# A change to a kernel

A Trainium2 kernel in raw Bass. Each change is traced through the code before it is run; then its result is given, and at the end why.

## The inputs

From the reference program:

~~~python
kernel_name = 'mk_gnn_resnorm_d1_gnn_r32_838e1e'
_drawn_inputs = setup_inputs
def setup_inputs(seed: int=0):
    np.random.seed(seed)
    _w = jnp.asarray
    def _rec_inputs():
        import jax
        import jax.numpy as jnp
        _gk = jax.random.key(seed)
        x = -0.0008691 + 1 * jax.random.normal(jax.random.fold_in(_gk, 1), (50000, 128), jnp.float32)
        src = jax.random.randint(jax.random.fold_in(_gk, 2), (25000,), 0, 50000, jnp.int32)
        dst = jnp.minimum((50000 * jax.random.uniform(jax.random.fold_in(_gk, 3), (25000,)) ** 2.0).astype(jnp.int32), 49999)
        _o = jnp.argsort(dst, stable=True)
        src = src[_o]
        dst = dst[_o]
        edge_attr_16 = -0.000191324 + 0.999809 * jax.random.normal(jax.random.fold_in(_gk, 11), (25000, 16), jnp.float32)
        return (x, src, dst, edge_attr_16)
    x, src, dst, edge_attr_16 = _rec_inputs()
    def _L0_gnn_setup():
        import jax, jax.numpy as jnp
        import numpy as np
        N_NODES = 10000
        N_EDGES = 10000
        IN_CH = 128
        LAYER = 128
        EDGE_DIM = 16
        def _edge_conv(x, src, dst, edge_attr, W, b, denom):
            msg = jnp.concatenate([x[src], edge_attr], axis=1) @ W + b
            s = jax.ops.segment_sum(msg, dst, num_segments=x.shape[0])
            return s / denom[:, None]
        key = jax.random.key(seed)
        ks = jax.random.split(key, 12)
        def w(k, shp):
            fan_in = shp[0]
            return jax.random.normal(k, shp, dtype=jnp.float32) / jnp.sqrt(jnp.float32(fan_in))
        return {'x': jax.random.normal(ks[0], (N_NODES, IN_CH), dtype=jnp.float32), 'edge_attr': jax.random.normal(ks[1], (N_EDGES, EDGE_DIM), dtype=jnp.float32), 'edge_index': jax.random.randint(ks[2], (2, N_EDGES), 0, N_NODES, dtype=jnp.int32), 'W0': w(ks[3], (IN_CH + EDGE_DIM, LAYER)), 'b0': jnp.zeros((LAYER,), jnp.float32), 'W1': w(ks[4], (LAYER + EDGE_DIM, LAYER)), 'b1': jnp.zeros((LAYER,), jnp.float32), 'W2': w(ks[5], (2 * LAYER + EDGE_DIM, LAYER)), 'b2': jnp.zeros((LAYER,), jnp.float32), 'W3': w(ks[6], (3 * LAYER + EDGE_DIM, LAYER)), 'b3': jnp.zeros((LAYER,), jnp.float32)}
    _L0_gnn_all = _L0_gnn_setup()
    _L0_gnn_in = {k: v for k, v in _L0_gnn_all.items() if k in ('W0', 'b0', 'W1', 'b1', 'W2', 'b2', 'W3', 'b3')}
    del _L0_gnn_all
    return {'x': x, 'src': src, 'dst': dst, 'edge_attr_16': edge_attr_16, 'L0_gnn_W0': _L0_gnn_in['W0'], 'L0_gnn_b0': _L0_gnn_in['b0'], 'L0_gnn_W1': _L0_gnn_in['W1'], 'L0_gnn_b1': _L0_gnn_in['b1'], 'L0_gnn_W2': _L0_gnn_in['W2'], 'L0_gnn_b2': _L0_gnn_in['b2'], 'L0_gnn_W3': _L0_gnn_in['W3'], 'L0_gnn_b3': _L0_gnn_in['b3']}
def setup_inputs(seed=0):
    import zlib
    import numpy as np
    out = dict(_drawn_inputs(seed))
    spreads = {'L0_gnn_b0': (0.0, 0.415),
     'L0_gnn_b1': (0.0, 0.477),
     'L0_gnn_b2': (0.0, 0.525),
     'L0_gnn_b3': (0.0, 0.1)}
    factors = {}
    for name, (base, spread) in spreads.items():
        noise = np.random.default_rng([zlib.crc32(name.encode()), seed]).standard_normal(out[name].shape)
        drawn = base * np.exp(spread * noise) if base else spread * noise
        out[name] = jnp.asarray(drawn.astype(out[name].dtype))
    for name, factor in factors.items():
        out[name] = (out[name] * factor).astype(out[name].dtype)
    return out
~~~

## The kernel

This version passes the check below. Parts that the changes do not touch are left out, as marked.

~~~python
import concourse.bass as bass
from concourse import mybir
from concourse.alu_op_type import AluOpType as ALU
from contextlib import ExitStack
P = 128
N, D, E, DE = 50000, 128, 25000, 16
T = (E + P - 1) // P
HALF = 7
BODY = 2 * HALF
IT = T // BODY
CT = 200
CG = 4
CW = CG * P
CIT = CT // (2 * CG)
NSEG = CT * P
WIN = 512
HI = (N + P - 1) // P
EW = DE + 4
EP = 3 * DE + 4
ES64 = 64
UNITS = T // HALF
EQ = 4
NQ = UNITS // EQ
WORDS = 49
FRONT, LAST = 4, 3
BLOCKS = ((0, 0), (0, 1), (0, 2), (1, 0), (1, 1), (2, 0))
EK = DE + 1
ES = len(BLOCKS) * EK
LR = 13
LCH = N // (P * LR)
LREST = N - LCH * LR * P
RING = 3
ZRING = 2
RUNITS = (0, 60, 66, 70, 76, 90, 110, 130, 160, CT)
LUNITS = (0, 20, 40, 50, 60, 70, 80, 110, 150, T)
NU = len(RUNITS) - 1
GS = 12
GN, GPK = CT // 2, 6
RB4 = 4
OHG = 6
W1 = D + 1
LROUND = (None, 8, 8, 8)
LSTAGE = (None, 4, 2)
def spread_chunks(n, places):
    return [(2 * i + 1) * places // (2 * n) for i in range(n)]
LPLACE = [None] + [spread_chunks(n, RUNITS[1] // 2) for n in LROUND[1:]]
SPLACE = [None] + [spread_chunks(n, LUNITS[1] // 2) for n in LSTAGE[1:]]
LNR = LROUND[1]
# ... lines 49 to 54 stand in the diff
LOOK_UNIT, EDGE_UNIT = 6, 13
SPAN = LR * P
ZROWS = 16
NZ = 2 * IT * P * ZROWS
PADROW = N + 176
SCH = T * P // 4
EARLY = 8
EPS = 1e-5
f32, bf16, f16 = mybir.dt.float32, mybir.dt.bfloat16, mybir.dt.float16
i32, u32 = mybir.dt.int32, mybir.dt.uint32
ACT = mybir.ActivationFunctionType
AX = mybir.AxisListType
def nested(e, count, u, end, body):
    if u < end:
        with e.If(count > u):
            body(u)
            nested(e, count, u + 1, end, body)
class Chain:
    def __init__(self, eng, sem):
        self.eng, self.sem, self.base, self.n = eng, sem, 0, 0
    def __call__(self, ins):
        self.n += 1
        ins.then_inc(self.sem, 1)
        self.eng.wait_ge(self.sem, self.base + self.n)
    def begin(self, ins):
        self.n += 1
        ins.then_inc(self.sem, 1)
    def sync(self):
        self.eng.wait_ge(self.sem, self.base + self.n)
    def loop(self, i, per):
        self.start, self.per = self.base + self.n, per
        self.base, self.n = i * per + self.start, 0
    def end(self, count):
        assert self.n == self.per, self.n
        self.base, self.n = count * self.per + self.start, 0
def gnn_kernel(nc, x, dst_t, prev_t, src_t, dst_rows, ea, wt, wr, vt, v3, part_of_block, unit_table, out):
    H = nc.dram_tensor("h_rows", [NSEG + 1, W1], f32).ap()
    TT = nc.dram_tensor("part_rows", [NSEG + 1, 4 * D], f32).ap()
    TT4 = TT.rearrange("r (f c) -> (r f) c", c=D)
    PL = nc.dram_tensor("listed_parts", [T * P, 2 * D], f32).ap()
    ZF = nc.dram_tensor("z_of_nodes", [NZ, D], f32).ap()
    SEA = nc.dram_tensor("sorted_features", [T * P, DE], f32).ap()
    SLD = nc.dram_tensor("src_low_rows", [T, P], f16).ap()
    SDT, SPT, SST = (nc.dram_tensor(f"sorted_{n}_t", [P * (T + 1), 1], i32).ap() for n in ("dst", "prev", "src"))
    with ExitStack() as ctx:
        sb = lambda n, s, d: ctx.enter_context(nc.sbuf_tensor(n, s, d))
        pb = lambda n: ctx.enter_context(nc.psum_tensor(n, [P, 512], f32))
        sem = lambda n: ctx.enter_context(nc.semaphore(n))
        UT = sb("UT", [P, NSEG], f32)
# ... lines 104 to 106 left out
        OH = ECS_[:, 0:OHG * 4 * P].rearrange("p (g j w) -> p g j w", g=OHG, j=2)
        G = sb("G", [P, BODY, W1 + 1], f32)
        SX = sb("SX", [P, 6 * 4 * D], f32)
        S = SX[:, 0:BODY * P].rearrange("p (j w) -> p j w", w=P)
# ... lines 111 to 113 left out
        LROWS = SX[:, 0:2 * LB * D].rearrange("p (b j c) -> p b j c", b=2, c=D)
        US = SX[:, BODY * P:BODY * P + 2 * CW]
        ET = sb("ET", [P, 2, CW], bf16)
        FAR = US[:, 0:HALF * P].rearrange("p (j w) -> p j w", w=P)
# ... lines 118 to 143 left out
        ut_ = sb("unit_table", [P, 5 * NU], f32)
# ... lines 145 to 168 left out
        shift = sb("shift", [P, RING, LR], f32)
        dev = sb("dev", [P, RING, 4, LR], f32)
        stat = sb("stat", [P, RING, LR, 6], f32)
        sd = sb("sd", [P, RING, LR], f32)
        rs = sb("rs", [P, RING, LR], f32)
# ... lines 174 to 177 left out
        first_blocks, second_bits = c0r[:, 0:CT // 2], c0r[:, CT // 2:CT]
# ... lines 179 to 203 left out
        SA = carve([BODY, 2 * P], bf16, 2)
        EF_START = at[0]
        EF = carve([2, EQ * HALF, DE], f32, 4)
        EB = carve([2, EQ * HALF, EP], bf16, 2)
        WEP = EF.rearrange("p b j w -> p (b j w)")[:, 0:6 * D].bitcast(bf16).rearrange("p (c w) -> p c w", w=4 * D)
        EB_END = at[0]
        LA = carve([2, HALF, P], f16, 2)
        OHW = carve([2, HALF, WORDS + 1], f16, 2)
        WI = carve([5, WORDS], i32, 4)
        WF = carve([3, WORDS], f32, 4)
        TAB = carve([2, WORDS], f16, 2)
        JUNK = LA.rearrange("p b j w -> p (b j w)")[:, 0:BODY * 2 * WORDS].rearrange("p (j w) -> p j w", w=2 * WORDS)
# ... lines 216 to 218 left out
        OS = carve([2, HALF * P], f16, 2)
# ... lines 220 to 225 left out
        ECS = carve([2 * CG, len(BLOCKS), EK], bf16, 2)
# ... lines 227 to 232 left out
        PARTS = slice(1, 4 * D + 1)
        at[0] = 0
        XL = carve([RING, LR * D], f32, 4)
        ZL = carve([ZRING, LR * D], f32, 4)
# ... lines 237 to 248 left out
        DB = UT[:, 0:T * P]
        SG = [pb("segp0"), pb("segp1")]
        LP = [pb("lp0"), pb("lp1")]
        TP, XB = pb("tp"), pb("xb")
        HP = [pb("hp0"), pb("hp1")]
        PBANK = HP + SG
        LPB = [h[:, :].bitcast(bf16) for h in LP]
        names = (
# ... lines 257 to 264 left out
            "ln_stat ln_sd shift_ready act_normed rest_in rest_done rest_out link_ln").split()
# ... lines 266 to 269 left out
        ones_built, group_summed, first_added, rest_copied = ([None] + [sem(f"{n}{k}") for k in (1, 2, 3)] for n in ("ones_built", "group_summed", "first_added", "rest_copied"))
# ... lines 271 to 278 left out
        ld_xz, st_o = ([sem(f"{n}{q}") for q in range(RING)] for n in ("ld_xz", "st_o"))
# ... lines 280 to 284 left out
        ut_rows = lambda q, w: UT[:, 2 * q * w:(2 * q + 2) * w].rearrange("p (j w) -> p j w", w=w)[:, :, 0:D]
        plrows = PL.rearrange("(b p) c -> p b c", p=P)
        RBANK = SG + HP
        LN_ROWS = LCH * SPAN
        xv = x[0:LN_ROWS, :].rearrange("(g p r) c -> g p (r c)", p=P, r=LR)
        zv = ZF[0:LN_ROWS, :].rearrange("(g p r) c -> g p (r c)", p=P, r=LR)
        zfill = ZF.rearrange("(g p q r) c -> g p q (r c)", p=P, q=ZROWS // CG, r=CG)
        ov = out[0:LN_ROWS, :].rearrange("(g p r) c -> g p (r c)", p=P, r=LR)
        one = lambda ap, g: ap[bass.ds(g, 1)]
        rows4 = lambda ap: ap.rearrange("o p j c -> (o p) j c")
        tile4 = lambda ap: ap.rearrange("p (j c) -> p j c", c=D)
        within = lambda value, most: nc.s_assert_within(value, 0, most, skip_runtime_bounds_check_because="a block or a row within its window, by the masks and the ranks it is packed from")
        def seg_steps(e):
            e.wait_ge(s["ec_ready"], 1)
            return e.value_load(counts[0:1, 0:1], min_val=1, max_val=CIT)
        def list_counts(e, which):
            e.wait_ge(s["list_ready"], 1)
            return [e.value_load(counts[0:1, c:c + 1], min_val=1, max_val=m) for c, m in which]
        UNITS_R, UNITS_L, GROUPS, PAIRS = (1, NU), (2, NU), (4, CT // 2), (5, T // 2)
        SCATTERS = HALF * 4 * 16
        def unsorted(e):
            e.wait_ge(s["order_known"], 1)
            return e.value_load(counts[0:1, 3:4], min_val=0, max_val=T * P)
        @block.sync
        def _(e):
# ... lines 310 to 335 left out
            e.dma_start(H[0:1, :], ZERO[0:1, 0:W1]).then_inc(s["zrow"], 16)
# ... lines 337 to 342 left out
            def load_features(q):
                b = q % 2
                rows = EF[:, b, :, :].rearrange("p (h j) w -> p h j w", h=EQ)
# ... lines 346 to 348 left out
                with e.If(bad > 0):
                    for h in range(EQ):
                        e.dma_start(rows[:, h, :, :], sea[q][:, h, :, :]).then_inc(ld_ea[b], 4 * (16 // EQ))
                with e.If(bad < 1):
                    for h in range(EQ):
                        e.dma_start(rows[:, h, :, :], eaq[q][:, h, :, :]).then_inc(ld_ea[b], 4 * (16 // EQ))
# ... lines 355 to 371 left out
            n_fill = e.value_load(counts[0:1, 0:1], min_val=1, max_val=CIT)
            for i in range(CIT):
                with e.If(n_fill <= i):
                    for b in (0, 1):
# ... lines 376 to 378 left out
                        e.dma_start(hrows[g], ZERO[:, 0:W1].unsqueeze(1).to_broadcast([P, CG, W1])).then_inc(s["zfill"], 16)
# ... lines 380 to 382 left out
            def store_products(i, b):
# ... lines 384 to 387 left out
                e.dma_start(rows4(one(hrows, g)), HS3[:, b, :, 0:W1]).then_inc(st_p[b], 16)
                e.dma_start(rows4(one(trows, g)), HS3[:, b, :, W1:W1 + 4 * D]).then_inc(st_p[b], 16)
# ... lines 390 to 393 left out
            n_e, n_l = list_counts(e, (UNITS_R, UNITS_L))
# ... lines 395 to 405 left out
            def load_chunk(c):
                b = c % RING
                if c >= RING:
                    e.wait_ge(st_o[b], 16 * (c // RING))
                e.dma_start(XL[:, b, :], xv[c]).then_inc(ld_xz[b], 16)
# ... lines 411 to 413 left out
            def chunk(c):
                if 1 <= c < LCH - 1:
                    load_chunk(c + 1)
            def round_chunks(k):
                for c in range(LROUND[k]):
                    chunk(LBASE[k] + c)
            def l_pairs(body, tail=None):
                def unit(u):
                    for q in range(LUNITS[u] // 2, LUNITS[u + 1] // 2):
                        body(q)
                    if tail:
                        tail(LUNITS[u + 1] // 2)
                unit(0)
                nested(e, n_l, 1, NU, unit)
            def store_rows(k, q):
                w, part = ((W1, 3), (D, 0))[k - 1]
                e.wait_ge(rows_made[k], q + 1)
                e.dma_start(lrows[:, 2 * q:2 * q + 2, part * D:(part + 1) * D], ut_rows(q, w)).then_inc(s["rows_out"], 16)
            def first_pair(q):
                for i, place in enumerate(SPLACE[1]):
                    if max(place - ADDLAG, 0) == q:
                        chunk(SBASE[1] + i)
# ... lines 436 to 448 left out
            def l_batches(part, here, done):
                def unit(u):
                    lo, hi = LUNITS[u] // LB, (LUNITS[u + 1] + LB - 1) // LB
                    for t in range(lo, hi):
                        done(t, min((t + 1) * LB, T) // 2)
                        if t + 2 < hi:
                            load_batch(t + 2, part, here)
                        for w in range(u + 1, NU):
                            if LUNITS[w] <= (t + 2) * LB < LUNITS[w + 1]:
                                with e.If(n_l > w):
                                    load_batch(t + 2, part, here)
                unit(0)
                nested(e, n_l, 1, NU, unit)
            def second_batch(t, end):
                for q in range(t * LB // 2, end):
                    store_rows(2, q)
                    if q in SPLACE[2]:
                        chunk(SBASE[2] + SPLACE[2].index(q))
# ... lines 467 to 487 left out
        def _(e):
# ... lines 489 to 512 left out
            last_node = e.snap(e.to_reg(N - 1))
            last_row = e.snap(e.to_reg(NSEG))
            last_sum = e.snap(e.to_reg(NZ - 1))
            last_part = e.snap(e.to_reg(4 * NSEG + 3))
            bad = unsorted(e)
            with e.If(bad > 0):
                with e.Fori(0, 2 * IT) as i:
# ... lines 520 to 522 left out
                    for j in range(HALF):
                        for dst_, rows_, w in ((SEA, SEF[:, j, :], 0), (SDT, SPAY[:, 0, j:j + 1], 1),
                                               (SST, SPAY[:, 1, j:j + 1], 1), (SPT, SPAY[:, 0, j:j + 1], 2)):
                            g.indirect_dma_start(dst_, bass.IndirectOffsetOnAxis(ap=SPOS[:, w, j:j + 1], axis=0), rows_, None,
# ... lines 527 to 540 left out
            for u in range(UNITS):
# ... lines 542 to 545 left out
                for j in range(HALF):
                    c = u * HALF + j
                    slot = c % BODY
                    g.indirect_dma_start(G[:, slot, 0:D], None, x, bass.IndirectOffsetOnAxis(ap=srci[:, c:c + 1].bitcast(u32), axis=0),
# ... lines 550 to 554 left out
            def scatter_step(i):
                    for b in (0, 1):
# ... lines 557 to 560 left out
                        for j in range(CG):
                            c = q * CG + j
                            g.indirect_dma_start(ZF, bass.IndirectOffsetOnAxis(ap=sum_rows[:, c:c + 1], axis=0), HS3[:, b, j, 3 * D + 1:4 * D + 1], None,
                                                 bounds_check=last_sum, oob_is_err=False).then_inc(scat[b], 16)
            nested(e, n_s, 0, CIT, scatter_step)
            n_e, n_l, n_q = list_counts(e, (UNITS_R, UNITS_L, PAIRS))
            e.wait_ge(s["zrow"], 32)
            n_z = e.value_load(counts[0:1, 6:7], min_val=0, max_val=CIT)
# ... lines 569 to 573 left out
            def gather_x(q):
# ... lines 575 to 578 left out
                for w in (0, 1):
                    b = 2 * q + w
                    g.indirect_dma_start(G[:, 2 * r + w, 0:D], None, x, bass.IndirectOffsetOnAxis(ap=node_x[:, b:b + 1], axis=0),
                                         bounds_check=last_node, oob_is_err=False).then_inc(x_here[r], 16)
            def round_(k, table, last):
                def unit(u):
                    for n in range(RUNITS[u], RUNITS[u + 1]):
                        if n >= GS:
                            e.wait_ge((first_added if k == 1 else group_summed)[k], (n - GS) // 2 + 1)
                        g.indirect_dma_start(G[:, n % GS, 0:W1 if k == 1 else D], None, table, bass.IndirectOffsetOnAxis(ap=take[k - 1][:, n:n + 1], axis=0),
                                             bounds_check=last, oob_is_err=False).then_inc(row_here[k][n % GS // 2], 16)
                unit(0)
                nested(e, n_e, 1, NU, unit)
            def gather_wide(q):
# ... lines 593 to 596 left out
                for w in (0, 1):
                    b = 2 * q + w
                    g.indirect_dma_start(wide_slot(r)[:, w, :], None, TT, bass.IndirectOffsetOnAxis(ap=wide_row[:, b:b + 1], axis=0),
                                         bounds_check=last_row, oob_is_err=False).then_inc(wide_here[r], 16)
            def l_units(unit):
                own = lambda u: unit(LUNITS[u] // 2, LUNITS[u + 1] // 2)
                own(0)
                nested(e, n_l, 1, NU, own)
            def first_rows(lo, hi):
                for q in range(lo, hi + XLAG):
                    if q < hi:
                        gather_wide(q)
                    if q - XLAG >= lo:
                        gather_x(q - XLAG)
                for q in range(hi - WRING, hi):
                    e.wait_ge(parts_out[q % WRING], 16 * (q // WRING + 1))
                e.sem_inc(s["pool_tick"], 1)
            def last_rows(lo, hi):
                for b in range(2 * lo, 2 * hi):
                    if b % LB == 0:
                        e.wait_ge(s["y_normed"], b // LB + 1)
                    g.indirect_dma_start(out, bass.IndirectOffsetOnAxis(ap=node_u[:, b:b + 1], axis=0), UT[:, b * D:(b + 1) * D], None,
# ... lines 619 to 630 left out
            for b in range(RING):
                e.wait_ge(st_o[b], 16 * (LCH // RING))
# ... lines 633 to 638 left out
        def _(e):
            a = nc.scalar
            win = [e.alloc_register(f"awin{j}") for j in range(BODY)]
# ... lines 642 to 644 left out
            def clear(lo, hi):
                return a.copy(UT[:, lo * CW:hi * CW].rearrange("p (c w) -> p c w", w=CW), ZERO[:, :].unsqueeze(1).to_broadcast([P, hi - lo, CW]))
# ... lines 647 to 651 left out
            a.copy(RB[:, 3 * D:4 * D], TP[:, 0:D]).then_inc(s["weights_in"], 1)
            e.wait_ge(s["weights_mm"], 2)
            a.copy(RB[:, 0:2 * D], HP[0][:, 0:2 * D]).then_inc(s["weights_in"], 1)
            e.wait_ge(s["weights_mm"], 3)
            a.copy(M[:, :], TP[:, 0:3 * D]).then_inc(s["weights_in"], 1)
            e.wait_ge(s["weights_mm"], 4)
            a.copy(WEF[0:ES, 0:3 * D], HP[1][0:ES, 0:3 * D]).then_inc(s["weights_in"], 1)
# ... lines 659 to 661 left out
            a.copy(srct[:, :], HP[0][0:T // 2, 0:2 * P]).then_inc(s["src_copied"], 1)
            def row_ones(u):
                rows = S[:, (u % 2) * HALF:(u % 2 + 1) * HALF, :]
# ... lines 665 to 668 left out
                for j in range(HALF):
                    c = u * HALF + j
                    last = a.activation(FAR[:, j, :], iota[:, 0:P], ACT.Abs, bias=rel[:, c:c + 1], scale=-1.0)
                last.then_inc(s["far"], 1)
                e.wait_ge(s["far"], u + 1)
                for lo, hi in ((0, FRONT), (FRONT, HALF)):
                    a.activation(rows[:, lo:hi, :], FAR[:, lo:hi, :], ACT.Relu, bias=unit1[:, 0:1], scale=-1.0).then_inc(s["row_built"], 1)
            def x_out(u):
                for q, lo in ((0, 0), (1, FRONT)):
                    a.load(win[0:1], s0r[0:1, u * HALF + lo:u * HALF + lo + 1])
                    w = a.snap(win[0], min_val=0, max_val=T * P - 1)
# ... lines 680 to 682 left out
                    first = UT[:, bass.ds(w, 1)]
                    a.activation(first, SG[q][:, 0:1], ACT.Identity, bias=first).then_inc(s["x_summed"], 1)
                    a.copy(UT[:, bass.ds(w + 1, CW - 1)], SG[q][:, 1:CW]).then_inc(s["x_summed"], 1)
                    a.copy(UT[:, bass.ds(w + CW, 1)], ZERO[:, 0:1]).then_inc(s["x_summed"], 1)
            clear_at = [*range(LOOK_UNIT), *range(EDGE_UNIT, EDGE_UNIT + IT - LOOK_UNIT)]
            def clear_sums(u):
                for q in (0, 1):
                    e.dma_start(zfill[2 * clear_at.index(u) + q], ZERO[:, :].unsqueeze(1).to_broadcast([P, ZROWS // CG, CW])).then_inc(s["cleared"], 16)
# ... lines 691 to 698 left out
            def edge_hi(i):
                e.wait_ge(s["et_mm"], i * 2 + 2)
                e.sem_inc(s["act_tick"], 1)
                a.copy(ECS[:, :, 0:3, :], ECv[:, bass.ds(i * 2 * CG, 2 * CG), 0:EK].unsqueeze(2).to_broadcast([P, 2 * CG, 3, EK])).then_inc(s["es_hi"], 1)
            def edge_mid(i):
                e.wait_ge(s["es_rest"], i + 1)
                a.copy(ECS[:, :, 3:5, :], ECR[:, :, :].unsqueeze(2).to_broadcast([P, 2 * CG, 2, EK])).then_inc(s["es_mid"], 1)
            def edge_cols(g):
# ... lines 707 to 709 left out
                    e.wait_ge(s["p_mm"], g * 4 + 4)
                a.copy(ET[0:ES, b, :], LPB[b][0:ES, 0:CW]).then_inc(s["et_copied"], 1)
            edge_hi(0)
            edge_mid(0)
            for g in (0, 1):
                edge_cols(g)
            edge_hi(1)
            edge_mid(1)
            def scale_products(i, b):
                g = i * 2 + b
                e.wait_ge(st_p[b], i * 32 + 32)
                if g >= 2:
                    e.wait_ge(scat[b], 64 * i)
                for j in (2, 3):
                    e.wait_ge(s["p_mm"], g * 4 + (j + 9))
                    a.activation(HS3[:, b, j, PARTS], PBANK[j][:, :], ACT.Identity, bias=zero1[:, 0:1], scale=inv[:, g * CG + j:g * CG + j + 1]).then_inc(s["p_act"], 1)
            def step(i):
                for b in (0, 1):
                    scale_products(i, b)
                    if i + 1 < CIT:
                        edge_cols(i * 2 + b + 2)
                if i + 1 == CIT:
                    e.sem_inc(s["et_copied"], 2)
                if i + 2 < CIT:
                    edge_hi(i + 2)
                    edge_mid(i + 2)
            nested(e, n_s, 0, CIT, step)
            n_e, n_l = list_counts(e, (UNITS_R, UNITS_L))
            def sqrt_rows(c):
                b = c % RING
                e.wait_ge(s["ln_stat"], c + 1)
                a.activation(sd[:, b, :], dev[:, b, 1, :], ACT.Sqrt, bias=eps[:, 0:1]).then_inc(s["ln_sd"], 1)
            def norm_rows(c):
                b = c % RING
                e.wait_ge(s["shift_ready"], c + 1)
                for r in range(LR):
                    k = slice(r * D, (r + 1) * D)
                    last = a.activation(XL[:, b, k], XL[:, b, k], ACT.Identity, bias=shift[:, b, r:r + 1], scale=rs[:, b, r:r + 1])
                last.then_inc(s["act_normed"], 1)
                e.wait_ge(s["act_normed"], c + 1)
                e.dma_start(ov[c], XL[:, b, :]).then_inc(st_o[b], 16)
            def chunk(c):
# ... lines 752 to 763 stand in the diff
                e.wait_ge(s["y_var"], t + 2)
                a.activation(sd_l[:, b, 0:n], dev_l[:, b, 1, 0:n], ACT.Sqrt, bias=eps[:, 0:1]).then_inc(s["y_sd"], 1)
                e.wait_ge(s["y_shift"], t + 1)
                for r in range(n):
                    c = t * LB + r
                    last = a.activation(UT[:, c * D:(c + 1) * D], UT[:, c * D:(c + 1) * D], ACT.Identity, bias=shift_l[:, b, r:r + 1], scale=rs_l[:, b, r:r + 1])
                last.then_inc(s["y_normed"], 1)
            def l_unit(u):
                for lo in range(LUNITS[u], LUNITS[u + 1], LB):
                    batch(lo // LB, min(LB, T - lo))
            l_unit(0)
            nested(e, n_l, 1, NU, l_unit)
        @block.vector
        def _(e):
            v = nc.vector
            link = Chain(e, s["dve"])
            for n, c in (("p_vec", 2),):
                e.sem_inc(s[n], c)
            v.memset(EC, 0.0)
            et = slice(0, T)
            e.wait_ge(s["ld_dst"], 16)
            e.wait_ge(s["ld_prev"], 16)
            link(v.tensor_tensor(flag[:, et], dsti[:, et], previ[:, et], ALU.is_lt))
            e.sem_inc(s["flags_in"], 1)
            e.wait_ge(s["flags_mm"], 1)
            link(v.reduce_sum(cf[:, 6:7], TP[:, et], AX.X))
            link(v.tensor_copy(counts[:, 3:4], cf[:, 6:7]))
            e.sem_inc(s["order_known"], 1)
            bad = unsorted(e)
            with e.If(bad > 0):
                slink = Chain(e, s["sort_dve"])
                e.wait_ge(s["const"], 2)
                e.wait_ge(s["ld_src"], 16)
                e.wait_ge(s["ld_bc"], 32)
                slink(v.tensor_copy(DB, DB.bitcast(i32)))
                slink(v.tensor_copy(nl[:, et], dsti[:, et]))
                slink(v.tensor_scalar(SBELOW, iota[:, 0:P], iotap[:, 0:1], None, ALU.is_lt))
                with e.Fori(0, 2 * IT) as i:
                    slink.loop(i, 22 * HALF)
                    for j in range(HALF):
                        c = bass.ds(i * HALF + j, 1)
                        d = nl[:, c]
                        own = UT[:, bass.ds((i * HALF + j) * P, P)]
# ... lines 807 to 825 left out
                slink(v.memset(UT[:, 0:EARLY * CW], 0.0))
# ... lines 827 to 859 left out
            spread = lambda t, lo, n: units(t)[:, :, lo:lo + 1].to_broadcast([P, UNITS, n])
# ... lines 861 to 873 left out
            def window_places(ranks_, width, block, within_):
                link(v.tensor_copy(within_[:, et], block[:, et]))
                v.tensor_scalar(block[:, et], within_[:, et], float(width), None, ALU.mult)
# ... lines 877 to 894 left out
            crows = [e.alloc_register(f"ewin{j}") for j in range(8)]
# ... lines 896 to 910 left out
            def word_ones(c):
# ... lines 912 to 916 left out
                k = slice(c * HALF, (c + 1) * HALF)
# ... lines 918 to 967 left out
            def select(c):
                e.wait_ge(s["look_mm"], c + 1)
                for j in range(HALF):
                    k = slice(c * HALF + j, c * HALF + j + 1)
                    bank, at_ = (LP, HP)[c % 2][j // FRONT], (j % FRONT) * 2 * WORDS
                    last = v.scalar_tensor_tensor(out=JUNK[:, (c % 2) * HALF + j, :], in0=iota2[:, :, :].rearrange("p q w -> p (q w)"),
                                                  scalar=his[:, k], in1=bank[:, at_:at_ + 2 * WORDS], op0=ALU.is_equal, op1=ALU.mult, accum_out=idx[:, k])
                last.then_inc(s["looked"], 1)
# ... lines 976 to 1020 left out
            def edge_parts(q):
# ... lines 1022 to 1026 left out
                hi_, mid, lo = (EB[:, b, :, w:w + DE] for w in (0, EW, EW + DE))
                c = slice(q * EQ * HALF, (q + 1) * EQ * HALF)
# ... lines 1029 to 1034 left out
                link(v.tensor_tensor(lo, f, mid, ALU.subtract))
                e.sem_inc(s["e_split"], 1)
            def edge_ones(c):
                if c >= 2:
                    e.wait_ge(s["e_mm"], c - 1)
                for j in range(HALF):
                    last = v.tensor_scalar(SA[:, (c % 2) * HALF + j, :], iotah[:, :], rela[:, c * HALF + j:c * HALF + j + 1], None, ALU.is_equal)
                last.then_inc(s["e_built"], 1)
            def edge_add(c):
                v.load(crows[0:1], c0r[0:1, c * HALF:c * HALF + 1])
                at_ = v.snap(crows[0], min_val=0, max_val=(CT - 4) * EW)
                e.wait_ge(s["e_mm"], c + 1)
                to = EC[:, bass.ds(at_, (HALF + 1) * EW)].rearrange("p (k w) -> p k w", w=EW)
# ... lines 1048 to 1052 left out
            def list_build(c):
# ... lines 1054 to 1056 left out
                chunk = slice(c * HALF, (c + 1) * HALF)
                v.tensor_tensor(SA2[:, b, :, :], iotah[:, 0:P].unsqueeze(1).to_broadcast([P, HALF, P]),
                                list_lo[:, chunk].unsqueeze(2).to_broadcast([P, HALF, P]), ALU.is_equal)
                link(v.tensor_tensor(HOT[:, b, :, :], iota[:, 0:HALF + 1].unsqueeze(1).to_broadcast([P, HALF, HALF + 1]),
                                     list_hi[:, chunk].unsqueeze(2).to_broadcast([P, HALF, HALF + 1]), ALU.is_equal))
                v.tensor_tensor(V32[:, b, :, :, :], V4[:, chunk, :].unsqueeze(2).to_broadcast([P, HALF, HALF + 1, 4]),
                                HOT[:, b, :, :].unsqueeze(3).to_broadcast([P, HALF, HALF + 1, 4]), ALU.mult).then_inc(s["a_built"], 1)
            def list_add(c):
                v.load(crows[1:2], list_block[0:1, c * HALF:c * HALF + 1])
                at_ = v.snap(crows[1], min_val=0, max_val=CT * 4)
                e.wait_ge(s["a_mm"], c + 1)
                to = AC[:, bass.ds(at_, (HALF + 1) * 4)]
# ... lines 1069 to 1098 left out
            def list_ranks():
# ... lines 1100 to 1115 left out
                for words, of, n, radix in ((second_bits, wlo, GPK, 2.0), (first_blocks, nodec, GPK // 2, 256.0)):
# ... lines 1117 to 1129 left out
                col = lambda q: ut_[:, q * NU:(q + 1) * NU]
                for at_, starts, sizes, total in ((1, 0, 1, cf[:, 1:2]), (4, 0, 2, cf[:, 1:2]), (2, 3, 1, cf[:, 6:7]), (5, 3, 4, cf[:, 6:7])):
                    link(v.scalar_tensor_tensor(out=wlo[:, 0:NU], in0=col(starts), scalar=total, in1=col(sizes), op0=ALU.is_lt, op1=ALU.mult, accum_out=cf[:, 3:4]))
# ... lines 1133 to 1190 left out
            nested(e, n_s, 3, CIT, step)
            n_e, n_l, n_g, n_q = list_counts(e, (UNITS_R, UNITS_L, GROUPS, PAIRS))
            lnk = Chain(e, s["link_ln"])
            def row_stats(b, rows, cols, src_):
                for r in range(rows):
                    last = v.bn_stats(stat[cols, b, r, :], src_[cols, r * D:(r + 1) * D])
                lnk(last)
                sm, var, df, vs = (dev[cols, b, q, 0:rows] for q in range(4))
                even, odd = stat[cols, b, 0:rows, 1], stat[cols, b, 0:rows, 4]
                v.tensor_tensor(sm, even, odd, ALU.add)
                v.tensor_tensor(vs, stat[cols, b, 0:rows, 2], stat[cols, b, 0:rows, 5], ALU.add)
                lnk(v.tensor_tensor(df, even, odd, ALU.subtract))
                lnk(v.scalar_tensor_tensor(out=df, in0=df, scalar=0.25, in1=df, op0=ALU.mult, op1=ALU.mult))
                return v.scalar_tensor_tensor(out=var, in0=vs, scalar=1.0 / D, in1=df, op0=ALU.mult, op1=ALU.add)
            al = slice(0, P)
            def stats_chunk(c):
                b = c % RING
                e.wait_ge(ld_xz[b], 32 * (c // RING + 1))
                lnk(v.tensor_tensor(XL[:, b, :], XL[:, b, :], ZL[:, c % ZRING, :], ALU.add))
                row_stats(b, LR, al, XL[:, b, :]).then_inc(s["ln_stat"], 1)
            def norm_chunk(c):
                b = c % RING
                e.wait_ge(s["ln_sd"], c + 1)
                lnk(v.reciprocal(rs[:, b, :], sd[:, b, :]))
                v.scalar_tensor_tensor(out=shift[:, b, :], in0=dev[:, b, 0, :], scalar=-0.5, in1=rs[:, b, :], op0=ALU.mult, op1=ALU.mult).then_inc(s["shift_ready"], 1)
            def chunk(c):
                stats_chunk(c)
                if c:
                    norm_chunk(c - 1)
            def build_ones(k, g):
                if g >= OHG:
                    e.wait_ge(group_summed[k], g - OHG + 1)
                if k == 1:
                    j = (2 * g) % GS
                    v.tensor_copy(G[:, j:j + 2, W1], pay[:, 2 * g:2 * g + 2])
                for j in (0, 1):
                    last = v.tensor_scalar(OH[:, g % OHG, j, :], iota[:, :], rel[:, 2 * g + j:2 * g + j + 1], None, ALU.is_equal)
                last.then_inc(ones_built[k], 1)
            def add_first(k, g, word, n):
                width = W1 if k == 1 else D
                bank = RBANK[g % RB4]
                w = within(v.snap((v.snap(word, min_val=0, max_val=2 ** 24 - 1) >> 8 * n & 255) * width), (T - 1) * width)
                e.wait_ge(group_summed[k], g + 1)
                if k == 1:
                    j = (2 * g) % GS
                    v.tensor_copy(l1_of_src[:, 2 * g:2 * g + 2], G[:, j:j + 2, 0])
                if g == 0:
                    v.tensor_copy(UT[:, 0:width], bank[:, 0:width]).then_inc(first_added[k], 1)
                else:
# ... lines 1240 to 1247 stand in the diff
                    for g in range(lo, hi + LAG):
                        if g < hi:
                            build_ones(k, g)
                        o = g - lo - LAG
                        if o >= 0:
                            if o % 3 == 0:
                                v.load(crows[0:1], first_blocks[0:1, lo + o:lo + o + 1])
                            add_first(k, lo + o, crows[0], o % 3)
                        if u == 0 and g < hi and g in LPLACE[k]:
                            chunk(LBASE[k] + LPLACE[k].index(g))
                unit(0)
                nested(e, n_e, 1, NU, unit)
                e.wait_ge(first_added[k], n_g)
                e.wait_ge(rest_copied[k], n_g)
                e.sem_inc(s["tick"], 1)
            def l_units(unit):
                own = lambda u: unit(LUNITS[u] // 2, LUNITS[u + 1] // 2)
                own(0)
                nested(e, n_l, 1, NU, own)
            def add_x(q):
                r = q % WRING
                e.wait_ge(x_here[r], X_BEFORE + 32 * (q // WRING + 1))
                own = wide_slot(r)[:, :, 2 * D:3 * D]
                v.tensor_tensor(own, own, G[:, 2 * r:2 * r + 2, 0:D], ALU.add).then_inc(s["z_added"], 1)
            def first_rows(lo, hi):
                for q in range(lo, hi + ADDLAG):
                    if q < hi:
                        r = q % WRING
                        rows = wide_slot(r)
                        e.wait_ge(wide_here[r], 32 * (q // WRING + 1))
                        v.tensor_copy(node_x[:, 2 * q:2 * q + 2], rows[:, :, 3 * D + 1]).then_inc(s["node_here"], 1)
                        for w in (0, 1):
                            b = 2 * q + w
                            own = UT[:, b * W1:b * W1 + D]
                            v.scalar_tensor_tensor(out=own, in0=own, scalar=rows[:, w, 3 * D:3 * D + 1], in1=rows[:, w, 0:D], op0=ALU.mult, op1=ALU.add)
                        v.tensor_copy(inv_l[:, 2 * q:2 * q + 2], rows[:, :, 3 * D])
                        v.tensor_copy(node_l[:, 2 * q:2 * q + 2], rows[:, :, 3 * D + 1]).then_inc(rows_made[1], 1)
                        if q in SPLACE[1]:
                            chunk(SBASE[1] + SPLACE[1].index(q))
                    if q - ADDLAG >= lo:
                        add_x(q - ADDLAG)
                for q in range(hi - WRING, hi):
                    e.wait_ge(parts_out[q % WRING], 16 * (q // WRING + 1))
                e.sem_inc(s["tick"], 1)
            def second_rows(lo, hi):
                for q in range(lo, hi):
# ... lines 1294 to 1296 left out
                    for w in (0, 1):
                        b = 2 * q + w
                        own = UT[:, b * D:(b + 1) * D]
                        last = v.scalar_tensor_tensor(out=own, in0=own, scalar=inv_l[:, b:b + 1], in1=LROWS[:, t % 2, b % LB, :], op0=ALU.mult, op1=ALU.add)
                    last.then_inc(rows_made[2], 1)
                    if q in SPLACE[2]:
                        chunk(SBASE[2] + SPLACE[2].index(q))
            def stats_batch(t, n):
                b = t % 2
                e.wait_ge(px_in[b], 16 * (t // 2 + 1))
                for r in range(n):
                    o = t * LB + r
                    own = UT[:, o * D:(o + 1) * D]
                    last = v.scalar_tensor_tensor(out=own, in0=own, scalar=inv_l[:, o:o + 1], in1=LROWS[:, b, r, :], op0=ALU.mult, op1=ALU.add)
                last.then_inc(s["z_made"], 1)
                e.wait_ge(s["z_made"], t + 1)
                for r in range(n):
                    o = t * LB + r
                    last = v.bn_stats(stat_l[:, b, r, :], UT[:, o * D:(o + 1) * D])
                lnk(last)
# ... lines 1317 to 1328 left out
            def last_rows(lo, hi):
                ts = [(b // LB, min(LB, T - b)) for b in range(2 * lo, 2 * hi, LB)]
# ... lines 1331 to 1336 left out
            q = slice(0, LREST)
# ... lines 1338 to 1347 left out
            own_col = UT[:, 0:T * W1].rearrange("p (b w) -> p b w", w=W1)[:, :, D]
# ... lines 1349 to 1373 left out
            norm_chunk(LCH - 1)
            l_units(last_rows)
        @block.tensor
        def _(e):
# ... lines 1378 to 1400 left out
            for w in (0, 1):
                last = t.transpose(HP[0][0:T // 2, w * P:(w + 1) * P], src_low[:, w * (T // 2):(w + 1) * (T // 2)], identf)
            last.then_inc(s["src_turned"], 1)
            xwin = [e.alloc_register(f"xwin{j}") for j in range(2)]
            ewin = [e.alloc_register(f"ewin_pe{j}") for j in range(1)]
            def block_start(word, j, step):
# ... lines 1407 to 1409 left out
                return within(t.snap(t.snap(word, min_val=0, max_val=2 ** 27 - 1) >> bits & 7 * step), (HALF - 1) * step)
            def row_start(word, j):
# ... lines 1412 to 1414 left out
                return within(t.snap(t.snap(word, min_val=0, max_val=2 ** 27 - 1) >> bits & 511), (FRONT - 1) * P)
            def x_unit(u):
                t.load(xwin, xpack[0:1, u::UNITS])
                for q, lo, hi in ((0, 0, FRONT), (1, FRONT, HALF)):
# ... lines 1419 to 1421 left out
                    for j in range(lo, hi):
                        slot = (u % 2) * HALF + j
                        w = row_start(xwin[q], j - lo)
                        if j == lo:
# ... lines 1426 to 1428 left out
                        t.matmul(SG[q][:, bass.ds(w, P)], G[:, slot, 0:D], S[:, slot, :], start=False, stop=j == hi - 1).then_inc(s["summed"], 1)
            def edge_chunk(c):
                b, q = c % 2, c // EQ
                t.load(ewin, epack[0:1, c:c + 1])
# ... lines 1433 to 1436 left out
                for j in range(HALF):
                    k = block_start(ewin[0], j, ES64)
                    for w in (0, 1):
                        last = t.matmul(LP[b][:, bass.ds(k + w * ES64, EP)], SA[:, b * HALF + j, w * P:(w + 1) * P],
                                        EB[:, q % 2, (c % EQ) * HALF + j, 0:EP], start=False, stop=j == HALF - 1 and w == 1)
                last.then_inc(s["e_mm"], 1)
            def word_sums(c):
                e.wait_ge(s["oh_built"], c + 1)
                for j in range(HALF):
                    last = t.matmul(TP[:, 0:WORDS], LA[:, c % 2, j, :], OHW[:, c % 2, j, 0:WORDS], start=c + j == 0, stop=c == UNITS - 1 and j == HALF - 1)
                last.then_inc(s["tab_mm"], 1)
            def edge_turn(g):
# ... lines 1449 to 1452 left out
                for j in range(CG):
                    last = t.transpose(LPB[b][0:ES, j * P:(j + 1) * P], ECS[:, b * CG + j, :, :].rearrange("p c w -> p (c w)"), ident[:, :])
                last.then_inc(s["et_mm"], 1)
            def look_up(c):
# ... lines 1457 to 1460 left out
                for j in range(HALF):
                    bank, at_ = (LP, HP)[b][j // FRONT], (j % FRONT) * 2 * WORDS
                    last = t.matmul(bank[:, at_:at_ + 2 * WORDS], OS[:, b, j * P:(j + 1) * P], TAB[:, :, :].rearrange("p q w -> p (q w)"), start=True, stop=True)
                last.then_inc(s["look_mm"], 1)
# ... lines 1465 to 1468 left out
            def list_chunk(c):
# ... lines 1470 to 1473 left out
                for j in range(HALF):
                    last = t.matmul(HP[b][:, 0:(HALF + 1) * 4], SA2[:, b, j, :], V32[:, b, j, :, :].rearrange("p k w -> p (k w)"), start=j == 0, stop=j == HALF - 1)
                last.then_inc(s["a_mm"], 1)
            for u in range(UNITS):
# ... lines 1478 to 1485 left out
                elif u < EDGE_UNIT:
# ... lines 1487 to 1501 left out
            def products(g):
                b = g % 2
                e.wait_ge(s["et_copied"], g + 3)
                for j in range(CG):
                    e.wait_ge(s["p_vec" if j < 2 else "p_act"], g * 2 + (j % 2 + 1))
                    c = slice(j * P, (j + 1) * P)
                    t.matmul(PBANK[j][:, :], ET[:, b, c], WE[:, :], start=True, stop=False)
                    t.matmul(PBANK[j][:, 0:3 * D], UT[:, (g * CG + j) * P:(g * CG + j + 1) * P], M[:, :], start=False, stop=True).then_inc(s["p_mm"], 1)
# ... lines 1510 to 1530 left out
            nested(e, n_s, 2, CIT, step)
            n_e, = list_counts(e, (UNITS_R,))
# ... lines 1533 to 1535 left out
            def sum_group(k, g, off):
                width, first = (W1, 1) if k == 1 else (D, 0)
                bank = RBANK[g % RB4]
                e.wait_ge(ones_built[k], g + 1)
                if g >= RB4:
                    e.wait_ge(first_added[k], g - RB4 + 1)
                    e.wait_ge(rest_copied[k], g - RB4 + 1)
                t.matmul(bank[:, 0:3 * width], ZH[:, 0:P], ZH[:, 0:3 * width], start=True, stop=False)
                e.wait_ge(row_here[k][g % (GS // 2)], 32 * (2 * g // GS + 1))
                for j in (0, 1):
                    slot = (2 * g + j) % GS
                    for w in (0, 1):
                        at_ = w * width if j == 0 else off * width + w * width
                        last = t.matmul(bank[:, bass.ds(at_, width)], OH[:, g % OHG, j, w * P:(w + 1) * P], G[:, slot, first:first + width],
                                        start=False, stop=j == 1 and w == 1)
                last.then_inc(group_summed[k], 1)
            for k in (1, 2, 3):
                def unit(u):
                    lo, hi = RUNITS[u] // 2, RUNITS[u + 1] // 2
                    for g in range(lo, hi):
                        n = (g - lo) % GPK
                        if n == 0:
                            t.load(ewin, second_bits[0:1, g:g + 1])
                        sum_group(k, g, t.snap(t.snap(ewin[0], min_val=0, max_val=2 ** GPK - 1) >> n & 1))
                unit(0)
                nested(e, n_e, 1, NU, unit)
def kernel(x, src, dst, edge_attr_16, L0_gnn_W0, L0_gnn_b0, L0_gnn_W1, L0_gnn_b1, L0_gnn_W2, L0_gnn_b2, L0_gnn_W3, L0_gnn_b3):
# ... lines 1563 to 1583 left out
    run, blk = np.array(RUNITS), np.array(LUNITS)
    starts = lambda a: np.concatenate([[-1], a[1:-1] * P])
    table = np.concatenate([starts(run), np.ones(NU), np.diff(run) // 2, starts(blk), np.diff(blk) // 2])
# ... lines 1587 to 1596 left out
~~~

## The check

Each version is built for the chip and then run in the instruction-level simulator with its race detector on. The run must end, and the outputs must be finite and agree with the reference within bounds. A version can fail by a data race, a semaphore race, a deadlock, NaN or inf, wrong values, a read of memory that it has not written, or a refusal by the build. The simulator fills memory that was never written with NaN and refuses most reads of bytes that still belong to an earlier tile. The race detector takes semaphore waits and drains, with what follows from them, as order. Queue order serves between TensorE's matmuls and transposes, except in the row-tile case below; on another engine it does not order a compute instruction's write after an earlier compute instruction's read, whatever the distance. It also counts as data races, when nothing orders them, two engines on one PSUM bank and 32-partition quadrant, reads included; two matmuls from different row tiles of one tiling mode into one bank and quadrant; and two Pool instructions in which different Q7 cores both read or both write the same 16 partitions, the cores being counted from each operand's start partition. A wait on an engine's compute instruction covers its earlier compute instructions. Most reads of SBUF or PSUM bytes last written under another tensor's name are refused, padding included.

## Change 1, to the kernel above

~~~diff
--- before.py
+++ after.py
@@ -49,6 +49,7 @@
 XLAG = 2
 WRING = 6
 ADDLAG = 3
+LAG = 4
 LBASE = (None, 0, LNR + LSTAGE[1], LNR + LSTAGE[1] + LROUND[2] + LSTAGE[2])
 SBASE = (None, LNR, LNR + LSTAGE[1] + LROUND[2])
 LB = 10
@@ -752,12 +753,56 @@
                 sqrt_rows(c)
                 if c:
                     norm_rows(c - 1)
-            for c in range(LNR):
-                chunk(c)
+            awin = e.alloc_register("rest_blocks")
+            def rest_copy(k, g, o):
+                width = W1 if k == 1 else D
+                if o % 3 == 0:
+                    a.load([awin], first_blocks[0:1, g:g + 1])
+                w = within(a.snap((a.snap(awin, min_val=0, max_val=2 ** 24 - 1) >> 8 * (o % 3) & 255) * width), (T - 1) * width)
+                e.wait_ge(first_added[k], g + 1)
+                if g:
+                    e.wait_ge(rest_copied[k], g)
+                a.copy(UT[:, bass.ds(w + width, 2 * width)], RBANK[g % RB4][:, width:3 * width]).then_inc(rest_copied[k], 1)
+            def norm_piece(c, lo, hi):
+                b = c % RING
+                if lo == 0:
+                    e.wait_ge(s["shift_ready"], c + 1)
+                for r in range(lo, hi):
+                    q = slice(r * D, (r + 1) * D)
+                    last = a.activation(XL[:, b, q], XL[:, b, q], ACT.Identity, bias=shift[:, b, r:r + 1], scale=rs[:, b, r:r + 1])
+                if hi == LR:
+                    last.then_inc(s["act_normed"], 1)
+                    e.wait_ge(s["act_normed"], c + 1)
+                    e.dma_start(ov[c], XL[:, b, :]).then_inc(st_o[b], 16)
+            def act_round(k):
+                def unit(u):
+                    lo, hi = RUNITS[u] // 2, RUNITS[u + 1] // 2
+                    rows = []
+                    for g in range(lo, hi + LAG):
+                        o = g - lo - LAG
+                        if o >= 0:
+                            rest_copy(k, lo + o, o)
+                        if u == 0 and g in LPLACE[k]:
+                            c = LBASE[k] + LPLACE[k].index(g)
+                            for piece in rows:
+                                norm_piece(*piece)
+                            sqrt_rows(c)
+                            rows = [(c - 1, r, min(r + 4, LR)) for r in range(0, LR, 4)] if c else []
+                        elif rows:
+                            norm_piece(*rows.pop(0))
+                    for piece in rows:
+                        norm_piece(*piece)
+                unit(0)
+                nested(e, n_e, 1, NU, unit)
+            act_round(1)
             e.wait_ge(s["y_var"], 1)
             a.activation(sd_l[0:LREST, 0, 0:1], dev_l[0:LREST, 0, 1, 0:1], ACT.Sqrt, bias=eps[0:LREST, 0:1]).then_inc(s["y_sd"], 1)
-            for c in range(LNR, LCH):
+            for c in range(LNR, LBASE[2]):
                 chunk(c)
+            act_round(2)
+            for c in range(SBASE[2], LBASE[3]):
+                chunk(c)
+            act_round(3)
             norm_rows(LCH - 1)
             def batch(t, n):
                 b = t % 2
@@ -1240,8 +1285,6 @@
                     e.wait_ge(rest_copied[k], g)
                     to = UT[:, bass.ds(w, width)]
                     v.tensor_tensor(to, to, bank[:, 0:width], ALU.add).then_inc(first_added[k], 1)
-                v.tensor_copy(UT[:, bass.ds(w + width, 2 * width)], bank[:, width:3 * width]).then_inc(rest_copied[k], 1)
-            LAG = 4
             def round_(k):
                 def unit(u):
                     lo, hi = RUNITS[u] // 2, RUNITS[u + 1] // 2
~~~

### Trace

1. The hunks.
- Hunk 1: `LAG = 4` becomes a module constant, seen by both engines.
- Hunk 2 (ScalarE): adds register `awin`, `rest_copy`, `norm_piece`, `act_round`. `rest_copy` reads `first_blocks` and `RBANK[g % RB4]` (SG0, SG1, HP0, HP1), writes `UT[w + width : w + 3*width]`, waits on `first_added[k]` and `rest_copied[k]`, increments `rest_copied[k]`. The chunks are reordered around three rounds, touching `XL`, `sd`, `ln_stat`, `ln_sd`, `shift_ready`, `act_normed`, `st_o`.
- Hunk 3 (VectorE): removes the copy of `bank[:, width:3 * width]` and its increment of `rest_copied[k]`; removes the local `LAG`. No wait goes with it.

2. Constants. T = 196. LCH = 50000 // 1664 = 30. LNR = 8, LBASE = (None, 0, 12, 22), SBASE = (None, 8, 20). LPLACE[k] = (2i+1)*30 // 16 = 1, 5, 9, 13, 16, 20, 24, 28. ScalarE runs chunks 0–7 (round 1), 8–11, 12–19 (round 2), 20–21, 22–29 (round 3), then `norm_rows(29)`. All 30 get a sqrt and a norm, in the vector's order. All places lie under 30, so `g in LPLACE[k]` fits the vector's `g < hi` test.

3. The window value. The vector loads `first_blocks[lo + o]` at `o % 3 == 0` and shifts by `8 * (o % 3)`. ScalarE calls `rest_copy(k, lo + o, o)`, loads at the same `g`, shifts alike. Unit 1: lo = 30, hi = 33, loop g = 30..36, o = 0, 1, 2 give groups 30, 31, 32 from one word. Is the word written before ScalarE loads it? The vector writes it in `list_ranks`; ScalarE passes `list_counts`, `e.wait_ge(s["list_ready"], 1)`, before `act_round(1)`. The increment of `list_ready` is left out. TensorE loads `second_bits`, produced in the same `for words, of, n, radix` loop, behind the same wait. `n_e` is loaded on ScalarE by that call, so both engines walk the same units.

4. PSUM bank, VectorE against ScalarE. The Trainium skill, "PSUM — Partial Sum Buffer", states that two engines on one bank and quadrant collide even when both read and the columns differ. Group g: the vector reads `bank[:, 0:width]` and increments `first_added[k]` on that instruction. ScalarE waits `first_added[k] >= g + 1` before reading columns width..3*width. Ordered. The vector's next read of that bank is group g + 4; before it stands `e.wait_ge(rest_copied[k], g)` with its own g + 4, covering ScalarE's copy g. Closed.

5. PSUM bank, TensorE against ScalarE. ScalarE's read follows the matmuls through `group_summed` → vector → `first_added`. TensorE reuses the bank at g + 4 after `e.wait_ge(rest_copied[k], g - RB4 + 1)`, which is g + 1. At a round boundary g < 4 has no such wait; TensorE waits on `ones_built[k]`, which the vector gives only after `e.wait_ge(rest_copied[k], n_g)` of the earlier round. That carries the order.

6. UT. With first blocks 0, 1, 1 for groups 0, 1, 2 at width 129: group 0 copies cols 0–128 on the vector, ScalarE writes 129–386. Group 1 adds into 129–257 after `rest_copied >= 1`; ScalarE then writes 258–515, after `first_added >= 2` and `rest_copied >= 1` (its own earlier write). Group 2 adds into 129–257 after `rest_copied >= 2`. The chain is strict: add g, copy g, add g + 1. Later readers of UT on the vector follow the wait for n_g at the round's end. Earlier readers of UT on other engines are covered as far as the vector's add g is, since copy g follows it. The copy is fp32 PSUM to fp32 SBUF, 258 columns inside one bank.

7. Semaphores. `rest_copied[k]` now has one incrementing engine, one increment per group, each behind a wait on the one before; a wait for value n can be met only by copy n − 1. Total n_g per round, as the vector expects. `act_normed` counts one per chunk, through `norm_piece` with `hi == LR` or `norm_rows`.

8. Deadlock between the two engines, round 1. Per loop step g the vector does build g, add g − 4, then chunk; ScalarE does copy g − 4, then sqrt or a piece.
- g = 1: vector `stats_chunk(0)`, ScalarE `sqrt_rows(0)`.
- g = 5: vector add 1 needs copy 0 (ScalarE step 4, needs add 0, done). Stats 1, `norm_chunk(0)` needs `ln_sd >= 1`, done. ScalarE copy 1, sqrt 1, rows = pieces of chunk 0.
- g = 6..9: pieces (0,4), (4,8), (8,12) at 6, 7, 8; at 9 the leftover (12,13) is flushed and stored, then sqrt 2.
- g = 13, 16: gap of three; two pieces flushed at 16.
- g = 28: sqrt 7; pieces of chunk 6 at 29..32, inside range(0, 34).
Every ScalarE wait points to a vector instruction of the same or an earlier step, and every vector wait to an earlier ScalarE step.

9. Does the later store block the loads? Sync's `chunk(c)` issues `load_chunk(c + 1)`, waiting `st_o >= 16 * ((c+1) // 3)`, the store of chunk c − 2. That store comes at the latest at ScalarE's place of chunk c, before `sqrt_rows(c)`. The vector needs load c + 1 only at its place c + 1. Load 3 needs store 0 at step 9, which needs add 5, `ones_built`, and gathers, none waiting on load 3. Rounds 2 and 3 begin with c = 12 and 22, whose pieces cover chunks 11 and 21 after `norm_chunk(11)`, `norm_chunk(21)` at the same step. No cycle.

10. Ring reuse of `rs`, `shift`, `sd`, `dev`. `norm_chunk(c)` overwrites slot c % 3 last read by the norm of chunk c − 3. It waits `ln_sd >= c + 1`, from `sqrt_rows(c)`, issued after the pieces of c − 3 and their `act_normed` wait. Covered. `sd` slot rewritten by sqrt c + 3 follows `ln_stat`, which comes after the reciprocal of chunk c on the vector. `dev` slot rewritten by stats c + 3 follows load c + 3, hence store c, hence sqrt c. Pieces write disjoint rows of `XL`; the store waits `act_normed` on the last piece, which covers the earlier ones.

11. The `y_var` wait. It moves from after `chunk(7)` to after round 1. Could the vector wait on `y_sd` or give `y_var` on the wrong side? The vector's rest section is left out (most of lines 1336–1373). It is defined after `round_`, and the old order already placed it after chunk 7 and before chunk 8 in ScalarE's stream; `own_col`, in W1 layout, follows it in the text. The printed lines show the vector running `round_` whole, so a wait on `y_sd` cannot lie within round 1; one placed before round 1 would have blocked the old code, whose chunks 0–7 need that round. Conversely `y_var` given before round 1 is harmless. Between rounds ScalarE's chunks 8–11 and 20–21 precede the rounds as on the vector.

12. Registers. One more ScalarE register plus snaps; the name `rest_blocks` is new. The register limit cannot be totalled from the printed lines, and the Trainium skill does not say.

13. Weighing. No race, cycle or value change was found. The riskiest new access is ScalarE's read of `RBANK[g % RB4]` beside the vector's read of the same bank, closed by `e.wait_ge(first_added[k], g + 1)` and by the vector's `e.wait_ge(rest_copied[k], g)`. Residual risk lies in register use and the left-out increment of `list_ready`. The version is expected to pass.

Verdict before the run: it passes the check (chance of passing: 80 in 100).

### Result

The version passed the check. It also gave the right result on a Trainium2 chip.

## Why change 1 passed

A near version failed with a data race:

~~~text
PsumBankConflict: PSUM bank conflict (core 0): Activation READ(segp0) and the earlier DVE READ(segp0) both use PSUM bank 0, partitions 0-31, and nothing orders them: the earlier instruction is DVE instruction #1220 and engine Activation is only synchronized with DVE instructions through #1209.
Prior Instruction I-17003 : DVE TensorCopy out=[dt.float32@UT_set:[[25600, 128], [1, 129]]] in=[dt.float32@segp0_set:[[512, 128], [1, 129]]]  update:S[first_added1]++1
Current Instruction I-7507 : ACT TensorCopy out=[dt.float32@UT_set:R[Activation_tmp_7516][[25600, 128], [1, 258]]] in=[dt.float32@segp0_set+129:[[512, 128], [1, 258]]]  update:S[rest_copied1]++1
~~~

From that version to this one:

~~~diff
--- before.py
+++ after.py
@@ -760,5 +760,5 @@
                     a.load([awin], first_blocks[0:1, g:g + 1])
                 w = within(a.snap((a.snap(awin, min_val=0, max_val=2 ** 24 - 1) >> 8 * (o % 3) & 255) * width), (T - 1) * width)
-                e.wait_ge(group_summed[k], g + 1)
+                e.wait_ge(first_added[k], g + 1)
                 if g:
                     e.wait_ge(rest_copied[k], g)
~~~

The riskiest new access is the ScalarE copy in `rest_copy`, which reads `RBANK[g % RB4][:, width:3 * width]` while VectorE's `add_first` reads `bank[:, 0:width]` of the same bank. Before the change both reads ran on VectorE. The rule comes from the Trainium skill, "PSUM — Partial Sum Buffer": two engines on one bank and quadrant collide even if both only read and the columns are disjoint. The check counts this as a race.

`e.wait_ge(first_added[k], g + 1)` closes it. The increment rides on VectorE's read itself, and that read follows `e.wait_ge(group_summed[k], g + 1)`, so the matmuls are covered too. In the other direction, `e.wait_ge(rest_copied[k], g)` holds VectorE's next add, and `e.wait_ge(rest_copied[k], g - RB4 + 1)` holds TensorE's reuse of the bank.

The near version waited on `group_summed[k]` instead. That ordered ScalarE after TensorE but not after VectorE. The message shows round 1, group 0: `RBANK = SG + HP` gives `segp0`. I-17003 is the `g == 0` copy of W1 = 129 columns, incrementing `first_added1`. I-7507 reads 258 columns from `segp0_set+129`, incrementing `rest_copied1`. The columns are disjoint, but the bank is the same and nothing orders the two reads. By the skill page such a collision raises an error on trn2; no run of the near version on a chip is shown here.

The trace in hindsight. Step 4 decided it: it applied the same-bank rule to two readers and closed it with the wait on `first_added[k]`, the one line the near version lacked. Steps 5, 6, 8 and 9 closed bank reuse, the `UT` chain and the cycles. The recount confirms LCH = 30, LBASE (0, 12, 22), SBASE (8, 20) and places 1, 5, 9, 13, 16, 20, 24, 28. Step 3 rested on the left-out increment of `list_ready`. Step 11 rested on the left-out vector lines around `y_var`. Step 12 could not total registers. The build and the run settle all three doubts: the register fit, and no race or hang was reported.

To carry over. When part of a PSUM evacuation moves to a second engine, check that its read waits on the other engine's read of the same bank, not only on the matmul. Disjoint columns and read-only access do not exempt the pair.
